# Completion signalling for the final output write-back of a fused ViT block (patch embedding, DoRA attention across images, top-4 mixture of experts)

A Trainium2 kernel in raw Bass, reviewed for correctness before it was run.

## The reference

~~~python
import numpy as np
import jax
import jax.numpy as jnp
def _softmax(x, axis=-1):
    return jax.nn.softmax(x, axis=axis)
def _gelu(x):
    return jax.nn.gelu(x, approximate=True)
def _silu(x):
    return jax.nn.silu(x)
def _sigmoid(x):
    return jax.nn.sigmoid(x)
def _layernorm(x, axis=-1, eps=1e-05):
    m = jnp.mean(x, axis=axis, keepdims=True)
    v = jnp.var(x, axis=axis, keepdims=True)
    return (x - m) / jnp.sqrt(v + eps)
def _scatter_add(tgt, idx, src, axis=0):
    return tgt.at[idx].add(src)
def _segment_sum(src, seg, n):
    return jax.ops.segment_sum(src, seg, n)
kernel_name = 'mk_vit_tower_d1_tok_img1024_r4_f052ff'
def setup_inputs(seed: int=0):
    np.random.seed(seed)
    _w = jnp.asarray
    def _rec_inputs():
        import jax
        import jax.numpy as jnp
        _rk = jax.random.key(seed)
        x = -0.00016672 + 0.999947 * jax.random.normal(jax.random.fold_in(_rk, 1), (16, 3, 96, 96), jnp.float32)
        return x
    x = _rec_inputs()
    def _L0_tok_setup():
        import jax, jax.numpy as jnp
        import numpy as np
        PATCH = 16
        EPS = 1e-05
        def _patchify(x, p):
            B, C, H, W = x.shape
            hp, wp = (H // p, W // p)
            x = x.reshape(B, C, hp, p, wp, p)
            x = x.transpose(0, 2, 4, 1, 3, 5)
            return x.reshape(B, hp * wp, C * p * p)
        key = jax.random.key(seed)
        ks = jax.random.split(key, 6)
        B, C, H = (64, 3, 96)
        E = 256
        P = PATCH
        N = (H // P) ** 2
        D = C * P * P
        x = jax.random.normal(ks[0], (B, C, H, H), dtype=jnp.float32)
        W = jax.random.normal(ks[1], (D, E), dtype=jnp.float32) * (1.0 / np.sqrt(D))
        b = jnp.zeros((E,), dtype=jnp.float32)
        cls_token = jax.random.normal(ks[2], (1, 1, E), dtype=jnp.float32) * 0.02
        pos_embedding = jax.random.normal(ks[3], (1, N + 1, E), dtype=jnp.float32) * 0.02
        gamma = jnp.ones((E,), dtype=jnp.float32)
        beta = jnp.zeros((E,), dtype=jnp.float32)
        return {'x': x, 'W': W, 'b': b, 'cls_token': cls_token, 'pos_embedding': pos_embedding, 'gamma': gamma, 'beta': beta}
    _L0_tok_all = _L0_tok_setup()
    _L0_tok_in = {k: v for k, v in _L0_tok_all.items() if k in ('W', 'b', 'cls_token', 'pos_embedding', 'gamma', 'beta')}
    del _L0_tok_all
    def _L0_attn_setup():
        import jax, jax.numpy as jnp
        import numpy as np
        E = 256
        H = 16
        HD = E // H
        R = 8
        T, B = (512, 2)
        def _dora_linear(x, m, V, A, Bm, b):
            Vu = V + Bm @ A
            W = m / (jnp.linalg.norm(Vu) + 1e-08) * Vu
            return x @ W.T + b
        key = jax.random.key(seed)
        ks = jax.random.split(key, 16)
        query = jax.random.normal(ks[0], (T, B, E), dtype=jnp.float32)
        kk = jax.random.normal(ks[1], (T, B, E), dtype=jnp.float32)
        vv = jax.random.normal(ks[2], (T, B, E), dtype=jnp.float32)
        def make_dora(k1, k2, k3, k4):
            w = jax.random.normal(k1, (E, E), dtype=jnp.float32) * E ** (-0.5)
            m = jnp.linalg.norm(w)
            V = w / m
            A = jax.random.normal(k2, (R, E), dtype=jnp.float32) * E ** (-0.5)
            Bm = jax.random.normal(k3, (E, R), dtype=jnp.float32) * 0.01
            b = jax.random.normal(k4, (E,), dtype=jnp.float32) * 0.01
            return (m, V, A, Bm, b)
        mag_q, dir_q, A_q, B_q, bias_q = make_dora(ks[3], ks[4], ks[5], ks[6])
        mag_v, dir_v, A_v, B_v, bias_v = make_dora(ks[7], ks[8], ks[9], ks[10])
        k_w = jax.random.normal(ks[11], (E, E), dtype=jnp.float32) * E ** (-0.5)
        k_b = jax.random.normal(ks[12], (E,), dtype=jnp.float32) * 0.01
        out_w = jax.random.normal(ks[13], (E, E), dtype=jnp.float32) * E ** (-0.5)
        out_b = jax.random.normal(ks[14], (E,), dtype=jnp.float32) * 0.01
        return dict(query=query, key=kk, value=vv, mag_q=mag_q, dir_q=dir_q, A_q=A_q, B_q=B_q, bias_q=bias_q, mag_v=mag_v, dir_v=dir_v, A_v=A_v, B_v=B_v, bias_v=bias_v, k_w=k_w, k_b=k_b, out_w=out_w, out_b=out_b)
    _L0_attn_all = _L0_attn_setup()
    _L0_attn_in = {k: v for k, v in _L0_attn_all.items() if k in ('key', 'value', 'mag_q', 'dir_q', 'A_q', 'B_q', 'bias_q', 'mag_v', 'dir_v', 'A_v', 'B_v', 'bias_v', 'k_w', 'k_b', 'out_w', 'out_b')}
    del _L0_attn_all
    def _L0_ffn_setup():
        import jax, jax.numpy as jnp
        import numpy as np
        ALPHA = 1.702
        LIMIT = 7.0
        EPS = 1e-05
        E = 16
        K = 4
        def _swiglu(h):
            x_glu = jnp.minimum(h[..., ::2], LIMIT)
            x_lin = jnp.clip(h[..., 1::2], LIMIT, LIMIT)
            return x_glu * jax.nn.sigmoid(ALPHA * x_glu) * (x_lin + 1.0)
        key = jax.random.key(seed)
        ks = jax.random.split(key, 7)
        B, T, H, I = (1, 512, 256, 256)
        x = jax.random.normal(ks[0], (B, T, H), jnp.float32)
        scale = jnp.ones((H,), jnp.float32)
        gate_w = jax.random.normal(ks[1], (E, H), jnp.float32) * 0.02
        gate_b = jnp.zeros((E,), jnp.float32)
        mlp1_w = jax.random.normal(ks[2], (E, 2 * I, H), jnp.float32) * 0.02
        mlp1_b = jax.random.normal(ks[3], (E, 2 * I), jnp.float32) * 0.02
        mlp2_w = jax.random.normal(ks[4], (E, H, I), jnp.float32) * 0.02
        mlp2_b = jax.random.normal(ks[5], (E, H), jnp.float32) * 0.02
        return dict(x=x, scale=scale, gate_w=gate_w, gate_b=gate_b, mlp1_w=mlp1_w, mlp1_b=mlp1_b, mlp2_w=mlp2_w, mlp2_b=mlp2_b)
    _L0_ffn_all = _L0_ffn_setup()
    _L0_ffn_in = {k: v for k, v in _L0_ffn_all.items() if k in ('scale', 'gate_w', 'gate_b', 'mlp1_w', 'mlp1_b', 'mlp2_w', 'mlp2_b')}
    del _L0_ffn_all
    return {'x': x, 'L0_tok_W': _L0_tok_in['W'], 'L0_tok_b': _L0_tok_in['b'], 'L0_tok_cls_token': _L0_tok_in['cls_token'], 'L0_tok_pos_embedding': _L0_tok_in['pos_embedding'], 'L0_tok_gamma': _L0_tok_in['gamma'], 'L0_tok_beta': _L0_tok_in['beta'], 'L0_attn_key': _L0_attn_in['key'], 'L0_attn_value': _L0_attn_in['value'], 'L0_attn_mag_q': _L0_attn_in['mag_q'], 'L0_attn_dir_q': _L0_attn_in['dir_q'], 'L0_attn_A_q': _L0_attn_in['A_q'], 'L0_attn_B_q': _L0_attn_in['B_q'], 'L0_attn_bias_q': _L0_attn_in['bias_q'], 'L0_attn_mag_v': _L0_attn_in['mag_v'], 'L0_attn_dir_v': _L0_attn_in['dir_v'], 'L0_attn_A_v': _L0_attn_in['A_v'], 'L0_attn_B_v': _L0_attn_in['B_v'], 'L0_attn_bias_v': _L0_attn_in['bias_v'], 'L0_attn_k_w': _L0_attn_in['k_w'], 'L0_attn_k_b': _L0_attn_in['k_b'], 'L0_attn_out_w': _L0_attn_in['out_w'], 'L0_attn_out_b': _L0_attn_in['out_b'], 'L0_ffn_scale': _L0_ffn_in['scale'], 'L0_ffn_gate_w': _L0_ffn_in['gate_w'], 'L0_ffn_gate_b': _L0_ffn_in['gate_b'], 'L0_ffn_mlp1_w': _L0_ffn_in['mlp1_w'], 'L0_ffn_mlp1_b': _L0_ffn_in['mlp1_b'], 'L0_ffn_mlp2_w': _L0_ffn_in['mlp2_w'], 'L0_ffn_mlp2_b': _L0_ffn_in['mlp2_b']}
def reference(x, L0_tok_W, L0_tok_b, L0_tok_cls_token, L0_tok_pos_embedding, L0_tok_gamma, L0_tok_beta, L0_attn_key, L0_attn_value, L0_attn_mag_q, L0_attn_dir_q, L0_attn_A_q, L0_attn_B_q, L0_attn_bias_q, L0_attn_mag_v, L0_attn_dir_v, L0_attn_A_v, L0_attn_B_v, L0_attn_bias_v, L0_attn_k_w, L0_attn_k_b, L0_attn_out_w, L0_attn_out_b, L0_ffn_scale, L0_ffn_gate_w, L0_ffn_gate_b, L0_ffn_mlp1_w, L0_ffn_mlp1_b, L0_ffn_mlp2_w, L0_ffn_mlp2_b):
    import jax
    import jax.numpy as jnp
    def _L0_tok_ref(x, W, b, cls_token, pos_embedding, gamma, beta):
        import jax, jax.numpy as jnp
        import numpy as np
        PATCH = 16
        EPS = 1e-05
        def _patchify(x, p):
            B, C, H, W = x.shape
            hp, wp = (H // p, W // p)
            x = x.reshape(B, C, hp, p, wp, p)
            x = x.transpose(0, 2, 4, 1, 3, 5)
            return x.reshape(B, hp * wp, C * p * p)
        B = x.shape[0]
        patches = _patchify(x, PATCH)
        tok = jnp.einsum('bnd,de->bne', patches, W) + b
        cls = jnp.broadcast_to(cls_token, (B, 1, tok.shape[-1]))
        h = jnp.concatenate([cls, tok], axis=1) + pos_embedding
        mu = jnp.mean(h, axis=-1, keepdims=True)
        var = jnp.mean(jnp.square(h - mu), axis=-1, keepdims=True)
        out = (h - mu) * jax.lax.rsqrt(var + EPS) * gamma + beta
        return out
    def _L0_attn_ref(query, key, value, mag_q, dir_q, A_q, B_q, bias_q, mag_v, dir_v, A_v, B_v, bias_v, k_w, k_b, out_w, out_b):
        import jax, jax.numpy as jnp
        import numpy as np
        E = 256
        H = 16
        HD = E // H
        R = 8
        T, B = (512, 2)
        def _dora_linear(x, m, V, A, Bm, b):
            Vu = V + Bm @ A
            W = m / (jnp.linalg.norm(Vu) + 1e-08) * Vu
            return x @ W.T + b
        Tq, Bq, _ = query.shape
        q = _dora_linear(query, mag_q, dir_q, A_q, B_q, bias_q)
        k = query @ k_w.T + k_b
        v = _dora_linear(query, mag_v, dir_v, A_v, B_v, bias_v)
        q = q.reshape(Tq, Bq * H, HD).transpose(1, 0, 2)
        k = k.reshape(Tq, Bq * H, HD).transpose(1, 0, 2)
        v = v.reshape(Tq, Bq * H, HD).transpose(1, 0, 2)
        scale = HD ** (-0.5)
        attn = jnp.einsum('nqd,nkd->nqk', q, k) * scale
        attn = jax.nn.softmax(attn, axis=-1)
        out = jnp.einsum('nqk,nkd->nqd', attn, v)
        out = out.transpose(1, 0, 2).reshape(Tq, Bq, E)
        out = out @ out_w.T + out_b
        return out
    def _L0_ffn_ref(x, scale, gate_w, gate_b, mlp1_w, mlp1_b, mlp2_w, mlp2_b):
        import jax, jax.numpy as jnp
        import numpy as np
        ALPHA = 1.702
        LIMIT = 7.0
        EPS = 1e-05
        E = 16
        K = 4
        def _swiglu(h):
            x_glu = jnp.minimum(h[..., ::2], LIMIT)
            x_lin = jnp.clip(h[..., 1::2], LIMIT, LIMIT)
            return x_glu * jax.nn.sigmoid(ALPHA * x_glu) * (x_lin + 1.0)
        t = x * jax.lax.rsqrt(jnp.mean(x * x, axis=-1, keepdims=True) + EPS) * scale
        g = jnp.einsum('bth,eh->bte', t, gate_w) + gate_b
        vals, idx = jax.lax.top_k(g, K)
        w = jax.nn.softmax(vals, axis=-1)
        route = jnp.sum(jax.nn.one_hot(idx, E, dtype=t.dtype) * w[..., None], axis=-2)
        route_e = jnp.moveaxis(route, -1, 0)
        def step(acc, p):
            w1, b1, w2, b2, r = p
            h = jnp.einsum('bth,ih->bti', t, w1) + b1
            s = _swiglu(h)
            y = jnp.einsum('bti,hi->bth', s, w2) + b2
            return (acc + r[..., None] * y, None)
        acc, _ = jax.lax.scan(step, jnp.zeros_like(x), (mlp1_w, mlp1_b, mlp2_w, mlp2_b, route_e))
        return x + acc
    h = _L0_tok_ref(x, L0_tok_W, L0_tok_b, L0_tok_cls_token, L0_tok_pos_embedding, L0_tok_gamma, L0_tok_beta)
    h = h + _L0_attn_ref(_layernorm(h, axis=-1), L0_attn_key, L0_attn_value, L0_attn_mag_q, L0_attn_dir_q, L0_attn_A_q, L0_attn_B_q, L0_attn_bias_q, L0_attn_mag_v, L0_attn_dir_v, L0_attn_A_v, L0_attn_B_v, L0_attn_bias_v, L0_attn_k_w, L0_attn_k_b, L0_attn_out_w, L0_attn_out_b)
    h = h + _L0_ffn_ref(_layernorm(h, axis=-1), L0_ffn_scale, L0_ffn_gate_w, L0_ffn_gate_b, L0_ffn_mlp1_w, L0_ffn_mlp1_b, L0_ffn_mlp2_w, L0_ffn_mlp2_b)
    return h
_drawn_inputs = setup_inputs
def setup_inputs(seed=0):
    import zlib
    import numpy as np
    out = dict(_drawn_inputs(seed))
    spreads = {'L0_tok_b': (0.0, 0.1),
     'L0_tok_gamma': (1.0, 0.2),
     'L0_tok_beta': (0.0, 0.1),
     'L0_ffn_scale': (1.0, 0.2),
     'L0_ffn_gate_b': (0.0, 0.1)}
    factors = {'L0_attn_bias_q': 8.0,
     'L0_attn_bias_v': 5.076,
     'L0_attn_k_b': 8.0,
     'L0_attn_out_b': 5.802,
     'L0_ffn_mlp1_b': 8.0,
     'L0_ffn_mlp2_b': 8.0}
    for name, (base, spread) in spreads.items():
        noise = np.random.default_rng([zlib.crc32(name.encode()), seed]).standard_normal(out[name].shape)
        drawn = base * np.exp(spread * noise) if base else spread * noise
        out[name] = jnp.asarray(drawn.astype(out[name].dtype))
    for name, factor in factors.items():
        out[name] = (out[name] * factor).astype(out[name].dtype)
    return out
~~~

## The kernel before

This version failed with a semaphore race:

~~~text
SemaphoreRace: SP (I-106) waits for semaphore $168 res_done >= 1, which can be met by DVE (I-1006) (incremented it to 1) and also by Activation (I-436) (incremented it to 3), Activation (I-437) (incremented it to 4): on hardware the wait may pass after either.
~~~

~~~python
import concourse.bass as bass
from concourse import mybir
from contextlib import ExitStack
P = 128
IMGS, CH, SIDE, PATCH = 16, 3, 96, 16
GRID = SIDE // PATCH
POS = GRID * GRID + 1
TOK = POS * IMGS
D_IN = CH * PATCH * PATCH
E = 256
HEADS, HD = 16, 16
RANK = 8
EXPERTS, TOPK, INNER = 16, 4, 256
KC = E // P
KD = D_IN // P
PPT = P // IMGS
HPC = P // HD
TILES = [(t * P, min(P, TOK - t * P)) for t in range((TOK + P - 1) // P)]
NT = len(TILES)
HALF = TOK // 2
ADD_ROWS = POS + 2
EPS = 1e-5
ALPHA, LIMIT = 1.702, 7.0
W1_AT, W2_AT = 0, KC * 2 * INNER
B1_AT = W2_AT + KC * E
W_COLS = B1_AT + 4
UNITS = 4
RING = 4
LAG = 2
def build(nc, x_t, w_tok, add_rows, add_sel, proj, dora, rows, cols, mags, gate, gate_b, b2, experts, consts, out):
    fp32 = mybir.dt.float32
    ALU = mybir.AluOpType
    ACT = mybir.ActivationFunctionType
    AX = mybir.AxisListType.X
    r_dram = nc.dram_tensor("route_scratch", [EXPERTS, TOK], fp32, kind="Internal").ap()
    with ExitStack() as ctx:
        def sb(name, shape):
            return ctx.enter_context(nc.sbuf_tensor(name, shape, fp32))
        def sem(name):
            return ctx.enter_context(nc.semaphore(name))
        xt = sb("xt", [P, KD, TOK])
        wt = sb("wt", [P, KD, E])
        addr = sb("addr", [ADD_ROWS, E])
        addsel = sb("addsel", [ADD_ROWS, TOK])
        pw = sb("pw", [P, 4, KC, E])
        dr = sb("dr", [RANK, 4, E])
        rowb = sb("rowb", [P, 4, E])
        colb = sb("colb", [P, 3, KC])
        mag = sb("mag", [P, 2])
        gw = sb("gw", [P, KC, EXPERTS])
        gb = sb("gb", [1, EXPERTS])
        b2s = sb("b2s", [EXPERTS, E])
        cst = sb("cst", [P, 2 * P + HPC])
        ident, ones, mask = cst[:, 0:P], cst[:, P:2 * P], cst[:, 2 * P:2 * P + HPC]
        phalf = sb("phalf", [P, 2])
        wqv = sb("wqv", [P, 2, KC, E])
        sq = sb("sq", [P, KC * E])
        ss = sb("ss", [P, 2])
        sst = sb("sst", [P, 2])
        nrm = sb("nrm", [P, 2])
        nrme = sb("nrme", [P, 2])
        nrmi = sb("nrmi", [P, 2])
        dsc = sb("dsc", [P, 2])
        st = sb("st", [P, 3, NT, 6])
        mv = sb("mv", [P, 3, NT, 2])
        ve = sb("ve", [P, 3, NT])
        rs = sb("rs", [P, 3, NT])
        hn = sb("hn", [P, NT, E])
        hg = sb("hg", [P, NT, E])
        h1 = sb("h1", [P, NT, E])
        hb = sb("hb", [P, NT, E])
        x2 = sb("x2", [P, NT, E])
        x2t = sb("x2t", [P, KC, TOK])
        qt = sb("qt", [P, KC, TOK])
        kt = sb("kt", [P, KC, TOK])
        qbd = sb("qbd", [P, KC, POS, HPC, IMGS])
        vs = sb("vs", [P, NT, E])
        mx = sb("mx", [P, NT, KC * PPT])
        sd = sb("sd", [P, NT, E])
        ex = sb("ex", [P, NT, E])
        sm = sb("sm", [P, NT, KC * PPT])
        smi = sb("smi", [P, NT, KC * PPT])
        pr = sb("pr", [P, NT, E])
        ptb = sb("ptb", [P, 2, HEADS, PPT, IMGS])
        os_ = sb("os", [P, NT, E])
        ot = sb("ot", [P, KC, TOK])
        h2 = sb("h2", [P, NT, E])
        rq = sb("rq", [P, NT])
        rm = sb("rm", [P, NT])
        re = sb("re", [P, NT])
        rr = sb("rr", [P, NT])
        rsc = sb("rsc", [P, NT])
        tn = sb("tn", [P, NT, E])
        tt = sb("tt", [P, KC, TOK])
        g = sb("g", [P, NT, EXPERTS])
        top = sb("top", [P, NT, 8])
        rep = sb("rep", [P, NT, EXPERTS])
        gmask = sb("gmask", [P, NT, EXPERTS])
        gd = sb("gd", [P, NT, EXPERTS])
        ge = sb("ge", [P, NT, EXPERTS])
        gm = sb("gm", [P, NT, EXPERTS])
        gs = sb("gs", [P, NT])
        gi = sb("gi", [P, NT])
        route = sb("route", [P, NT, EXPERTS])
        rt = sb("rt", [EXPERTS, TOK])
        we = sb("we", [P, 2, W_COLS])
        bl = sb("bl", [P, 2, 2])
        rb = sb("rb", [P, 2, TOK])
        ring = qbd[:, :, :, :, :].rearrange("p c n h q -> p (c n h q)")[:, 0:7 * RING * HALF].rearrange(
            "p (i b n) -> p i b n", i=7, b=RING)
        xg, sg, sr, li, lc, xs, sw = (ring[:, i] for i in range(7))
        res = x2t
        bank = [ctx.enter_context(nc.psum_tensor(f"bank{i}", [P, 512], fp32)) for i in range(8)]
        in_x = [sem(f"in_x{i}") for i in range(2)]
        in_add, in_small, in_proj, in_ffn = sem("in_add"), sem("in_small"), sem("in_proj"), sem("in_ffn")
        w_in = [sem("w_in0"), sem("w_in1")]
        rb_in = [sem("rb_in0"), sem("rb_in1")]
        r_out = sem("r_out")
        y_out = sem("y_out")
        dve_c = sem("dve_chain")
        pool_c = sem("pool_chain")
        half_set = sem("half_set")
        dora_mm, dora_w, dora_sq, dora_sum, dora_tot, dora_nrm, dora_s = (
            sem(n) for n in ("dora_mm", "dora_w", "dora_sq", "dora_sum", "dora_tot", "dora_nrm", "dora_s"))
        emb, var_ready, rstd, hn_done, h1_done = (sem(n) for n in ("emb", "var_ready", "rstd", "hn_done", "h1_done"))
        x2_done, x2t_mm, x2t_done = sem("x2_done"), sem("x2t_mm"), sem("x2t_done")
        qk_mm, qk_done, qbd_done, qbd_pool = sem("qk_mm"), sem("qk_done"), sem("qbd_done"), sem("qbd_pool")
        v_mm, v_done = sem("v_mm"), sem("v_done")
        s_mm, s_sub, s_exp, p_done = sem("s_mm"), sem("s_sub"), sem("s_exp"), sem("p_done")
        pt_mm, pt_act, pt_dve = sem("pt_mm"), sem("pt_act"), sem("pt_dve")
        o_mm, o_done, ot_mm, ot_done = sem("o_mm"), sem("o_done"), sem("ot_mm"), sem("ot_done")
        a_mm, h2_done, tn_done, tt_mm, tt_done = sem("a_mm"), sem("h2_done"), sem("tn_done"), sem("tt_mm"), sem("tt_done")
        g_mm, g_sub, g_exp, r_done, rt_mm, rt_done = (
            sem(n) for n in ("g_mm", "g_sub", "g_exp", "r_done", "rt_mm", "rt_done"))
        b1_plus, up_mm, xg_done, li_done, sg_done, lc_done, sr_done, xs_done, sw_done, down_mm = (
            sem(n) for n in ("b1_plus", "up_mm", "xg_done", "li_done", "sg_done", "lc_done", "sr_done", "xs_done", "sw_done",
                             "down_mm"))
        res_done = sem("res_done")
        def acc(c, hf):
            return bank[4 + 2 * c + hf][:, 0:HALF]
        def slot(s):
            w1 = we[:, s, W1_AT:W2_AT].rearrange("p (k m i) -> p k m i", k=KC, m=4)
            w2 = we[:, s, W2_AT:B1_AT].rearrange("p (k m i) -> p k m i", k=KC, m=KC)
            return w1, w2, we[:, s, B1_AT:W_COLS]
        block = ctx.enter_context(nc.Block())
        @block.sync
        def _(sp):
            xsrc = x_t.rearrange("(k p) n -> p k n", p=P)
            wsrc = w_tok.rearrange("(k p) n -> p k n", p=P)
            for i in range(2):
                ks = slice(i * KD // 2, (i + 1) * KD // 2)
                sp.dma_start(wt[:, ks, :], wsrc[:, ks, :]).then_inc(in_x[i], 16)
                sp.dma_start(xt[:, ks, :], xsrc[:, ks, :]).then_inc(in_x[i], 16)
            sp.dma_start(pw[:, :, :, :], proj.rearrange("m (k p) n -> p m k n", p=P)).then_inc(in_proj, 16)
            def load_expert(e, s):
                sp.dma_start(we[:, s, :], experts[bass.ds(e, 1), :, :].rearrange("a p n -> (a p) n")).then_inc(w_in[s], 16)
            def load_route(e, s):
                sp.dma_start(rb[:, s, :], r_dram[bass.ds(e, 1), :].to_broadcast([P, TOK])).then_inc(rb_in[s], 16)
            for s in range(2):
                load_expert(s, s)
            sp.wait_ge(rt_done, NT)
            sp.dma_start(r_dram[:, :], rt[:, :]).then_inc(r_out, 16)
            sp.wait_ge(r_out, 16)
            for s in range(2):
                load_route(s, s)
            with sp.Fori(1, EXPERTS // 2) as i:
                for s in range(2):
                    sp.wait_ge(down_mm, (i - 1) * (2 * UNITS) + UNITS * (s + 1))
                    load_expert(i * 2 + s, s)
                    load_route(i * 2 + s, s)
            for hf in range(2):
                sp.wait_ge(res_done, hf + 1)
                sp.dma_start(out.rearrange("(k p) n -> p k n", p=P)[:, :, hf * HALF:(hf + 1) * HALF],
                             res[:, :, hf * HALF:(hf + 1) * HALF]).then_inc(y_out, 16)
            sp.wait_ge(y_out, 32)
        @block.gpsimd
        def _(pool):
            n = [0]
            def link(ins):
                n[0] += 1
                ins.then_inc(pool_c, 1)
                pool.wait_ge(pool_c, n[0])
            nc.gpsimd.memset(phalf[:, 0:1], -0.5)
            nc.gpsimd.memset(phalf[:, 1:2], 0.5).then_inc(half_set, 1)
            pool.wait_ge(half_set, 1)
            def inv_root(ln, t, rows_):
                nc.gpsimd.tensor_tensor(rs[0:rows_, ln, t:t + 1], ve[0:rows_, ln, t:t + 1], phalf[0:rows_, 0:1],
                                        ALU.pow).then_inc(rstd, 1)
            for t, (_, n_) in enumerate(TILES):
                pool.wait_ge(var_ready, t + 1)
                inv_root(0, t, n_)
                if t == 0:
                    pool.wait_ge(in_small, 16 * 8)
                pool.wait_ge(hn_done, t + 1)
                link(nc.gpsimd.tensor_tensor(hg[0:n_, t, :], hn[0:n_, t, :], rowb[0:n_, 0, :], ALU.mult))
                nc.gpsimd.tensor_tensor(h1[0:n_, t, :], hg[0:n_, t, :], rowb[0:n_, 1, :], ALU.add).then_inc(h1_done, 1)
            for t, (_, n_) in enumerate(TILES):
                pool.wait_ge(var_ready, NT + t + 1)
                inv_root(1, t, n_)
            pool.wait_ge(dora_tot, 1)
            nc.gpsimd.tensor_tensor(nrm[:, :], sst[:, :], phalf[:, 1:2].to_broadcast([P, 2]), ALU.pow).then_inc(dora_nrm, 1)
            pool.wait_ge(h1_done, NT)
            for t, (_, n_) in enumerate(TILES):
                ins = nc.gpsimd.tensor_tensor(hb[0:n_, t, :], h1[0:n_, t, :], rowb[0:n_, 3, :], ALU.add)
            ins.then_inc(qbd_pool, 1)
            for t, (_, n_) in enumerate(TILES):
                pool.wait_ge(var_ready, 2 * NT + 2 * t + 1)
                inv_root(2, t, n_)
                pool.wait_ge(var_ready, 2 * NT + 2 * t + 2)
                nc.gpsimd.tensor_tensor(rr[0:n_, t:t + 1], re[0:n_, t:t + 1], phalf[0:n_, 0:1], ALU.pow).then_inc(rstd, 1)
            def unit(at, u):
                b, s, hf = u % RING, u // UNITS, u % 2
                if u % UNITS == 0:
                    pool.wait_ge(rb_in[s], (at + 1) * 16)
                pool.wait_ge(sg_done, at * (2 * UNITS) + u + 1)
                nc.gpsimd.tensor_tensor(sr[:, b, :], sg[:, b, :], rb[:, s, hf * HALF:(hf + 1) * HALF],
                                        ALU.mult).then_inc(sr_done, 1)
                nc.gpsimd.tensor_scalar(lc[:, b, :], li[:, b, :], LIMIT + 1, LIMIT + 1, ALU.max, ALU.min).then_inc(lc_done, 1)
            with pool.Fori(0, EXPERTS // 2) as i:
                for u in range(2 * UNITS):
                    unit(i, u)
        @block.scalar
        def _(act):
            for dst, src in ((addr, add_rows), (addsel, add_sel)):
                act.dma_start(dst[:, :], src).then_inc(in_add, 16)
            act.dma_start(cst[:, :], consts).then_inc(in_small, 16)
            act.dma_start(dr[:, :, :], dora).then_inc(in_small, 16)
            act.dma_start(mag[:, :], mags.to_broadcast([P, 2])).then_inc(in_small, 16)
            act.dma_start(rowb[:, :, :], rows.rearrange("(a m) n -> a m n", a=1).to_broadcast([P, 4, E])).then_inc(in_small, 16)
            act.dma_start(colb[:, :, :], cols).then_inc(in_small, 16)
            act.dma_start(gw[:, :, :], gate).then_inc(in_small, 16)
            act.dma_start(gb[:, :], gate_b).then_inc(in_small, 16)
            act.dma_start(b2s[:, :], b2).then_inc(in_small, 16)
            for m in range(2):
                act.wait_ge(dora_w, m + 1)
                if m:
                    act.wait_ge(dora_sq, 1)
                nc.scalar.activation(sq[:, :], wqv[:, m, :, :].rearrange("p k n -> p (k n)"), ACT.Square,
                                     accum_out=ss[:, m:m + 1]).then_inc(dora_sq, 1)
            act.wait_ge(in_small, 16 * 8)
            for t, (at, n_) in enumerate(TILES):
                act.wait_ge(x2t_mm, t + 1)
                nc.scalar.copy(x2t[:, :, at:at + n_], bank[2 + t % 2][:, 0:KC * n_].rearrange("p (k n) -> p k n", k=KC)
                               ).then_inc(x2t_done, 1)
            act.wait_ge(dora_s, 1)
            for hf in range(2):
                for c in range(KC):
                    u = KC * hf + c
                    a, b = hf * HALF, (hf + 1) * HALF
                    act.wait_ge(qk_mm, u + 1)
                    nc.scalar.activation(qt[:, c, a:b], bank[4 + 2 * (u % 2)][:, 0:HALF], ACT.Identity,
                                         bias=colb[:, 0, c:c + 1], scale=dsc[:, 0:1])
                    nc.scalar.activation(kt[:, c, a:b], bank[5 + 2 * (u % 2)][:, 0:HALF], ACT.Identity,
                                         bias=colb[:, 1, c:c + 1]).then_inc(qk_done, 1)
            for t, (at, n_) in enumerate(TILES):
                w = KC * (n_ // IMGS) * IMGS
                act.wait_ge(s_sub, t + 1)
                nc.scalar.activation(ex[:, t, 0:w], sd[:, t, 0:w], ACT.Exp, scale=HD ** -0.5).then_inc(s_exp, 1)
            for t, (at, n_) in enumerate(TILES):
                act.wait_ge(pt_mm, t + 1)
                if t >= 2:
                    act.wait_ge(o_mm, t - 1)
                for j in range(PPT // 2, PPT):
                    if j < n_ // IMGS:
                        ins = nc.scalar.activation(
                            ptb[0:n_, t % 2, :, j, :], bank[t % 2][0:n_, 0:E].rearrange("p (h q) -> p h q", h=HEADS),
                            ACT.Copy, scale=mask[0:n_, j:j + 1])
                ins.then_inc(pt_act, 1)
                if t:
                    act.wait_ge(o_mm, t)
                    m_ = TILES[t - 1][1]
                    nc.scalar.copy(os_[0:m_, t - 1, :], bank[2 + (t - 1) % 2][0:m_, 0:E]).then_inc(o_done, 1)
            act.wait_ge(o_mm, NT)
            m_ = TILES[NT - 1][1]
            nc.scalar.copy(os_[0:m_, NT - 1, :], bank[2 + (NT - 1) % 2][0:m_, 0:E]).then_inc(o_done, 1)
            for t, (at, n_) in enumerate(TILES):
                act.wait_ge(ot_mm, t + 1)
                nc.scalar.copy(ot[:, :, at:at + n_], bank[4 + t % 2][:, 0:KC * n_].rearrange("p (k n) -> p k n", k=KC)
                               ).then_inc(ot_done, 1)
            for t, (at, n_) in enumerate(TILES):
                act.wait_ge(tt_mm, t + 1)
                for c in range(KC):
                    ins = nc.scalar.activation(tt[:, c, at:at + n_], bank[2 + t % 2][:, c * n_:(c + 1) * n_], ACT.Copy,
                                               scale=colb[:, 2, c:c + 1])
                ins.then_inc(tt_done, 1)
            for t, (at, n_) in enumerate(TILES):
                act.wait_ge(g_sub, t + 1)
                nc.scalar.activation(ge[0:n_, t, :], gd[0:n_, t, :], ACT.Exp).then_inc(g_exp, 1)
            for t, (at, n_) in enumerate(TILES):
                act.wait_ge(rt_mm, t + 1)
                nc.scalar.copy(rt[:, at:at + n_], bank[2 + t % 2][0:EXPERTS, 0:n_]).then_inc(rt_done, 1)
            def unit(at, u):
                b, s, j = u % RING, u // UNITS, (u % UNITS) // 2
                if u % UNITS == 0:
                    act.wait_ge(b1_plus, at * 2 + s + 1)
                act.wait_ge(up_mm, at * (2 * UNITS) + u + 1)
                nc.scalar.activation(li[:, b, :], bank[2 * (u % 2) + 1][:, 0:HALF], ACT.Identity,
                                     bias=bl[:, s, j:j + 1]).then_inc(li_done, 1)
                act.wait_ge(xg_done, at * (2 * UNITS) + u + 1)
                nc.scalar.activation(sg[:, b, :], xg[:, b, :], ACT.Sigmoid, scale=ALPHA).then_inc(sg_done, 1)
            with act.Fori(0, EXPERTS // 2) as i:
                for u in range(2 * UNITS):
                    unit(i, u)
            act.wait_ge(down_mm, EXPERTS * UNITS)
            for hf in range(2):
                nc.scalar.copy(res[:, 1, hf * HALF:(hf + 1) * HALF], acc(1, hf)).then_inc(res_done, 1)
        @block.vector
        def _(dve):
            n = [0]
            def link(ins):
                n[0] += 1
                ins.then_inc(dve_c, 1)
                dve.wait_ge(dve_c, n[0])
            dve.wait_ge(in_proj, 16)
            for m in range(2):
                dve.wait_ge(dora_mm, m + 1)
                nc.vector.tensor_tensor(wqv[:, m, :, :], pw[:, m, :, :],
                                        bank[4 + m][:, 0:KC * E].rearrange("p (k n) -> p k n", k=KC),
                                        ALU.add).then_inc(dora_w, 1)
            def stats(ln, t, rows_, src):
                link(nc.vector.bn_stats(st[0:rows_, ln, t, :], src))
                link(nc.vector.bn_aggr(mv[0:rows_, ln, t, :], st[0:rows_, ln, t, :]))
                nc.vector.tensor_scalar_add(ve[0:rows_, ln, t:t + 1], mv[0:rows_, ln, t, 1:2], EPS).then_inc(var_ready, 1)
            def norm(ln, t, rows_, dst, src, done):
                dve.wait_ge(rstd, ln * NT + t + 1)
                nc.vector.tensor_scalar(dst[0:rows_, t, :], src, mv[0:rows_, ln, t, 0:1], rs[0:rows_, ln, t:t + 1],
                                        ALU.subtract, ALU.mult).then_inc(done, 1)
            for t in range(NT + 1):
                if t < NT:
                    dve.wait_ge(emb, t + 1)
                    stats(0, t, TILES[t][1], bank[t % 2][0:TILES[t][1], 0:E])
                if t:
                    norm(0, t - 1, TILES[t - 1][1], hn, bank[(t - 1) % 2][0:TILES[t - 1][1], 0:E], hn_done)
            for t in range(NT + 1):
                if t < NT:
                    dve.wait_ge(h1_done, t + 1)
                    stats(1, t, TILES[t][1], h1[0:TILES[t][1], t, :])
                if t:
                    norm(1, t - 1, TILES[t - 1][1], x2, h1[0:TILES[t - 1][1], t - 1, :], x2_done)
            dve.wait_ge(dora_sum, 1)
            nc.vector.tensor_copy(sst[:, :], bank[6][:, 0:2]).then_inc(dora_tot, 1)
            dve.wait_ge(dora_nrm, 1)
            link(nc.vector.tensor_scalar_add(nrme[:, :], nrm[:, :], 1e-8))
            link(nc.vector.reciprocal(nrmi[:, :], nrme[:, :]))
            nc.vector.tensor_tensor(dsc[:, :], nrmi[:, :], mag[:, :], ALU.mult).then_inc(dora_s, 1)
            dve.wait_ge(dora_s, 1)
            for t, (_, n_) in enumerate(TILES):
                dve.wait_ge(v_mm, t + 1)
                nc.vector.scalar_tensor_tensor(out=vs[0:n_, t, :], in0=bank[t % 2][0:n_, 0:E], scalar=dsc[0:n_, 1:2],
                                               in1=rowb[0:n_, 2, :], op0=ALU.mult, op1=ALU.add).then_inc(v_done, 1)
            dve.wait_ge(qk_done, 2 * KC)
            for c in range(KC):
                for j in range(HPC):
                    ins = nc.vector.tensor_scalar(qbd[:, c, :, j, :], qt[:, c, :].rearrange("p (n q) -> p n q", q=IMGS),
                                                  mask[:, j:j + 1], None, ALU.mult)
            ins.then_inc(qbd_done, 1)
            for t in range(NT + 1):
                if t < NT:
                    gn = KC * (TILES[t][1] // IMGS)
                    sc = bank[4 + t % 2][:, 0:gn * IMGS].rearrange("p (g k) -> p g k", k=IMGS)
                    dve.wait_ge(s_mm, t + 1)
                    link(nc.vector.tensor_reduce(mx[:, t, 0:gn], sc, AX, ALU.max))
                    nc.vector.tensor_tensor(sd[:, t, 0:gn * IMGS].rearrange("p (g k) -> p g k", k=IMGS), sc,
                                            mx[:, t, 0:gn].unsqueeze(2).to_broadcast([P, gn, IMGS]),
                                            ALU.subtract).then_inc(s_sub, 1)
                if t:
                    gn = KC * (TILES[t - 1][1] // IMGS)
                    e3 = ex[:, t - 1, 0:gn * IMGS].rearrange("p (g k) -> p g k", k=IMGS)
                    dve.wait_ge(s_exp, t)
                    link(nc.vector.tensor_reduce(sm[:, t - 1, 0:gn], e3, AX, ALU.add))
                    link(nc.vector.reciprocal(smi[:, t - 1, 0:gn], sm[:, t - 1, 0:gn]))
                    nc.vector.tensor_tensor(pr[:, t - 1, 0:gn * IMGS].rearrange("p (g k) -> p g k", k=IMGS), e3,
                                            smi[:, t - 1, 0:gn].unsqueeze(2).to_broadcast([P, gn, IMGS]),
                                            ALU.mult).then_inc(p_done, 1)
            for t, (_, n_) in enumerate(TILES):
                dve.wait_ge(pt_act, t + 1)
                if t >= 2:
                    dve.wait_ge(o_mm, t - 1)
                for j in range(PPT // 2):
                    if j < n_ // IMGS:
                        ins = nc.vector.tensor_scalar(
                            ptb[0:n_, t % 2, :, j, :], bank[t % 2][0:n_, 0:E].rearrange("p (h q) -> p h q", h=HEADS),
                            mask[0:n_, j:j + 1], None, ALU.mult)
                ins.then_inc(pt_dve, 1)
            dve.wait_ge(qbd_pool, 1)
            for t, (_, n_) in enumerate(TILES):
                dve.wait_ge(a_mm, t + 1)
                nc.vector.tensor_tensor(h2[0:n_, t, :], bank[t % 2][0:n_, 0:E], hb[0:n_, t, :], ALU.add).then_inc(h2_done, 1)
                dve.wait_ge(h2_done, t + 1)
                stats(2, t, n_, h2[0:n_, t, :])
                raise_ = 2 * NT + 2 * t
                dve.wait_ge(rstd, raise_ + 1)
                one = slice(t, t + 1)
                link(nc.vector.tensor_tensor(rq[0:n_, one], rs[0:n_, 2, one], rs[0:n_, 2, one], ALU.mult))
                link(nc.vector.tensor_tensor(rm[0:n_, one], rq[0:n_, one], mv[0:n_, 2, t, 1:2], ALU.mult))
                nc.vector.tensor_scalar_add(re[0:n_, one], rm[0:n_, one], EPS).then_inc(var_ready, 1)
                dve.wait_ge(rstd, raise_ + 2)
                link(nc.vector.tensor_tensor(rsc[0:n_, one], rs[0:n_, 2, one], rr[0:n_, one], ALU.mult))
                nc.vector.tensor_scalar(tn[0:n_, t, :], h2[0:n_, t, :], mv[0:n_, 2, t, 0:1], rsc[0:n_, one],
                                        ALU.subtract, ALU.mult).then_inc(tn_done, 1)
            for t, (_, n_) in enumerate(TILES):
                dve.wait_ge(g_mm, t + 1)
                link(nc.vector.tensor_copy(g[0:n_, t, :], bank[t % 2][0:n_, 0:EXPERTS]))
                link(nc.vector.max(top[0:n_, t, :], g[0:n_, t, :]))
                nc.vector.tensor_scalar(gd[0:n_, t, :], g[0:n_, t, :], top[0:n_, t, 0:1], None,
                                        ALU.subtract).then_inc(g_sub, 1)
                link(nc.vector.memset(top[0:n_, t, TOPK:8], -3.0e38))
                link(nc.vector.match_replace(rep[0:n_, t, :], top[0:n_, t, :], g[0:n_, t, :], 3.0e38))
                link(nc.vector.tensor_single_scalar(gmask[0:n_, t, :], rep[0:n_, t, :], 2.9e38, ALU.is_ge))
                dve.wait_ge(g_exp, t + 1)
                link(nc.vector.tensor_tensor(gm[0:n_, t, :], ge[0:n_, t, :], gmask[0:n_, t, :], ALU.mult))
                link(nc.vector.tensor_reduce(gs[0:n_, t:t + 1], gm[0:n_, t, :], AX, ALU.add))
                link(nc.vector.reciprocal(gi[0:n_, t:t + 1], gs[0:n_, t:t + 1]))
                nc.vector.tensor_scalar(route[0:n_, t, :], gm[0:n_, t, :], gi[0:n_, t:t + 1], None,
                                        ALU.mult).then_inc(r_done, 1)
            def first(at, u):
                b, s, j = u % RING, u // UNITS, (u % UNITS) // 2
                _, _, b1 = slot(s)
                if u % UNITS == 0:
                    dve.wait_ge(w_in[s], (at + 1) * 16)
                    nc.vector.tensor_scalar_add(bl[:, s, :], b1[:, 2:4], 1.0).then_inc(b1_plus, 1)
                dve.wait_ge(up_mm, at * (2 * UNITS) + u + 1)
                nc.vector.tensor_scalar(xg[:, b, :], bank[2 * (u % 2)][:, 0:HALF], b1[:, j:j + 1], LIMIT,
                                        ALU.add, ALU.min).then_inc(xg_done, 1)
            def second(at, u):
                b = u % RING
                dve.wait_ge(sr_done, at * (2 * UNITS) + u + 1)
                nc.vector.tensor_tensor(xs[:, b, :], xg[:, b, :], sr[:, b, :], ALU.mult).then_inc(xs_done, 1)
                dve.wait_ge(xs_done, at * (2 * UNITS) + u + 1)
                dve.wait_ge(lc_done, at * (2 * UNITS) + u + 1)
                if isinstance(at, int):
                    if u >= RING:
                        dve.wait_ge(down_mm, at * (2 * UNITS) + u + 1 - RING)
                else:
                    dve.wait_ge(down_mm, at * (2 * UNITS) + u + 1 - RING)
                nc.vector.tensor_tensor(sw[:, b, :], xs[:, b, :], lc[:, b, :], ALU.mult).then_inc(sw_done, 1)
            for u in range(2 * UNITS):
                first(0, u)
                if u:
                    second(0, u - 1)
            with dve.Fori(1, EXPERTS // 2) as i:
                for u in range(2 * UNITS):
                    first(i, u)
                    second(i - 1 if u == 0 else i, (u - 1) % (2 * UNITS))
            second(EXPERTS // 2 - 1, 2 * UNITS - 1)
            dve.wait_ge(down_mm, EXPERTS * UNITS)
            for hf in range(2):
                nc.vector.tensor_copy(res[:, 0, hf * HALF:(hf + 1) * HALF], acc(0, hf)).then_inc(res_done, 1)
        @block.tensor
        def _(pe):
            mm = nc.tensor.matmul
            pe.wait_ge(in_small, 16 * 8)
            for m in range(2):
                for k in range(KC):
                    ins = mm(bank[4 + m][:, k * E:(k + 1) * E], dr[:, 2 * m, k * P:(k + 1) * P], dr[:, 2 * m + 1, :],
                             start=(k == 0), stop=True, skip_group_check=True)
                ins.then_inc(dora_mm, 1)
            pe.wait_ge(in_add, 32)
            for t, (at, n_) in enumerate(TILES):
                if t >= 2:
                    pe.wait_ge(hn_done, t - 1)
                o = bank[t % 2][0:n_, 0:E]
                mm(o, addsel[:, at:at + n_], addr[:, :], start=True, stop=False)
                for k in range(KD):
                    if t == 0 and k % (KD // 2) == 0:
                        pe.wait_ge(in_x[k // (KD // 2)], 32)
                    ins = mm(o, xt[:, k, at:at + n_], wt[:, k, :], start=False, stop=(k == KD - 1))
                ins.then_inc(emb, 1)
            pe.wait_ge(dora_sq, 2)
            mm(bank[6][:, 0:2], ones, ss[:, :], start=True, stop=True).then_inc(dora_sum, 1)
            def turn(dst, src, n_, done):
                for c in range(KC):
                    ins = nc.tensor.transpose(dst[:, c * n_:(c + 1) * n_], src[:, c * P:(c + 1) * P], ident[0:n_, 0:n_])
                ins.then_inc(done, 1)
            for t, (at, n_) in enumerate(TILES):
                pe.wait_ge(x2_done, t + 1)
                if t >= 2:
                    pe.wait_ge(x2t_done, t - 1)
                turn(bank[2 + t % 2], x2[0:n_, t, :], n_, x2t_mm)
            pe.wait_ge(x2t_done, NT)
            pe.wait_ge(dora_tot, 1)
            for hf in range(2):
                for c in range(KC):
                    u = KC * hf + c
                    if u >= 2:
                        pe.wait_ge(qk_done, u - 1)
                    for w, o in ((wqv[:, 0], bank[4 + 2 * (u % 2)]), (pw[:, 2], bank[5 + 2 * (u % 2)])):
                        for k in range(KC):
                            ins = mm(o[:, 0:HALF], w[:, k, c * P:(c + 1) * P], x2t[:, k, hf * HALF:(hf + 1) * HALF],
                                     start=(k == 0), stop=(k == KC - 1))
                    ins.then_inc(qk_mm, 1)
            for t, (at, n_) in enumerate(TILES):
                if t >= 2:
                    pe.wait_ge(v_done, t - 1)
                for k in range(KC):
                    ins = mm(bank[t % 2][0:n_, 0:E], x2t[:, k, at:at + n_], wqv[:, 1, k, :], start=(k == 0),
                             stop=(k == KC - 1))
                ins.then_inc(v_mm, 1)
            pe.wait_ge(qbd_done, 1)
            for t, (at, n_) in enumerate(TILES):
                if t >= 2:
                    pe.wait_ge(s_sub, t - 1)
                pn = n_ // IMGS
                for c in range(KC):
                    for j in range(pn):
                        pos = t * PPT + j
                        o = (c * pn + j) * IMGS
                        ins = mm(bank[4 + t % 2][:, o:o + IMGS], qbd[:, c, pos, :, :].rearrange("p h q -> p (h q)"),
                                 kt[:, c, pos * IMGS:(pos + 1) * IMGS], start=True, stop=True)
                ins.then_inc(s_mm, 1)
            def turn_p(t):
                n_ = TILES[t][1]
                pe.wait_ge(p_done, t + 1)
                if t >= 2:
                    pe.wait_ge(pt_dve, t - 1)
                for c in range(KC):
                    ins = nc.tensor.transpose(bank[t % 2][0:n_, c * P:(c + 1) * P], pr[:, t, c * n_:(c + 1) * n_], ident)
                ins.then_inc(pt_mm, 1)
            pe.wait_ge(v_done, NT)
            turn_p(0)
            for t, (at, n_) in enumerate(TILES):
                if t + 1 < NT:
                    turn_p(t + 1)
                pe.wait_ge(pt_act, t + 1)
                pe.wait_ge(pt_dve, t + 1)
                if t >= 2:
                    pe.wait_ge(o_done, t - 1)
                for h in range(HEADS):
                    ins = mm(bank[2 + t % 2][0:n_, h * HD:(h + 1) * HD],
                             ptb[0:n_, t % 2, h, 0:n_ // IMGS, :].rearrange("p n q -> p (n q)"),
                             vs[0:n_, t, h * HD:(h + 1) * HD], start=True, stop=True)
                ins.then_inc(o_mm, 1)
            for t, (at, n_) in enumerate(TILES):
                pe.wait_ge(o_done, t + 1)
                if t >= 2:
                    pe.wait_ge(ot_done, t - 1)
                turn(bank[4 + t % 2], os_[0:n_, t, :], n_, ot_mm)
            for t, (at, n_) in enumerate(TILES):
                pe.wait_ge(ot_done, t + 1)
                if t >= 2:
                    pe.wait_ge(h2_done, t - 1)
                for k in range(KC):
                    ins = mm(bank[t % 2][0:n_, 0:E], ot[:, k, at:at + n_], pw[:, 3, k, :], start=(k == 0),
                             stop=(k == KC - 1))
                ins.then_inc(a_mm, 1)
            for t, (at, n_) in enumerate(TILES):
                pe.wait_ge(tn_done, t + 1)
                if t >= 2:
                    pe.wait_ge(tt_done, t - 1)
                turn(bank[2 + t % 2], tn[0:n_, t, :], n_, tt_mm)
            pe.wait_ge(tt_done, NT)
            for t, (at, n_) in enumerate(TILES):
                if t >= 2:
                    pe.wait_ge(r_done, t - 1)
                o = bank[t % 2][0:n_, 0:EXPERTS]
                for k in range(KC):
                    mm(o, tt[:, k, at:at + n_], gw[:, k, :], start=(k == 0), stop=False)
                mm(o, ones[0:1, 0:n_], gb[:, :], start=False, stop=True).then_inc(g_mm, 1)
            for t, (at, n_) in enumerate(TILES):
                pe.wait_ge(r_done, t + 1)
                if t >= 2:
                    pe.wait_ge(rt_done, t - 1)
                nc.tensor.transpose(bank[2 + t % 2][0:EXPERTS, 0:n_], route[0:n_, t, :], ident[0:n_, 0:n_]
                                    ).then_inc(rt_mm, 1)
            pe.wait_ge(rt_done, NT)
            for c in range(KC):
                for hf in range(2):
                    lo, hi = hf * HALF, (hf + 1) * HALF
                    mm(acc(c, hf), b2s[:, c * P:(c + 1) * P], rt[:, lo:hi], start=True, stop=False)
                    for t, (at, n_) in enumerate(TILES):
                        a, b = max(at, lo), min(at + n_, hi)
                        if a < b:
                            mm(acc(c, hf)[:, a - lo:b - lo], h2[0:n_, t, c * P:(c + 1) * P], ident[0:n_, a - at:b - at],
                               start=False, stop=False)
            def up(at, u):
                s, j, hf = u // UNITS, (u % UNITS) // 2, u % 2
                w1, _, _ = slot(s)
                if u % UNITS == 0:
                    pe.wait_ge(w_in[s], (at + 1) * 16)
                if not isinstance(at, int) or at * 2 * UNITS + u >= 2:
                    pe.wait_ge(xg_done, at * (2 * UNITS) + u - 1)
                    pe.wait_ge(li_done, at * (2 * UNITS) + u - 1)
                for m in range(2):
                    for k in range(KC):
                        ins = mm(bank[2 * (u % 2) + m][:, 0:HALF], w1[:, k, 2 * m + j, :],
                                 tt[:, k, hf * HALF:(hf + 1) * HALF], start=(k == 0), stop=(k == KC - 1))
                ins.then_inc(up_mm, 1)
            def down(at, u, last=False):
                s, j, hf, b = u // UNITS, (u % UNITS) // 2, u % 2, u % RING
                _, w2, _ = slot(s)
                pe.wait_ge(sw_done, at * (2 * UNITS) + u + 1)
                for c in range(KC):
                    ins = mm(acc(c, hf), w2[:, j, c, :], sw[:, b, :], start=False, stop=last)
                ins.then_inc(down_mm, 1)
            for u in range(LAG):
                up(0, u)
            with pe.Fori(0, EXPERTS // 2 - 1) as i:
                for u in range(2 * UNITS):
                    down(i, u)
                    if u + LAG < 2 * UNITS:
                        up(i, u + LAG)
                    else:
                        up(i + 1, u + LAG - 2 * UNITS)
            for u in range(2 * UNITS):
                down(EXPERTS // 2 - 1, u, u >= 2 * UNITS - 2)
                if u + LAG < 2 * UNITS:
                    up(EXPERTS // 2 - 1, u + LAG)
def kernel(**inputs):
    import numpy as np
    import concourse.bacc as bacc
    from concourse import mybir as mb
    from concourse.bass_utils import run_bass_kernel_spmd as run
    a = {k: np.asarray(v) for k, v in inputs.items()}
    f = np.float32
    x = a["x"].reshape(IMGS, CH, GRID, PATCH, GRID, PATCH).transpose(1, 3, 5, 2, 4, 0).reshape(D_IN, TOK - IMGS)
    x_t = np.concatenate([np.zeros((D_IN, IMGS), f), x], axis=1)
    add_rows = np.concatenate([a["L0_tok_pos_embedding"][0], a["L0_tok_b"][None], a["L0_tok_cls_token"][0]])
    sel = np.zeros((ADD_ROWS, TOK), f)
    for p in range(POS):
        sel[p, p * IMGS:(p + 1) * IMGS] = 1
    sel[POS, IMGS:] = 1
    sel[POS + 1, :IMGS] = 1
    def col(v):
        return v.reshape(KC, P).T
    w1 = a["L0_ffn_mlp1_w"].reshape(EXPERTS, INNER, 2, KC, P).transpose(0, 4, 3, 2, 1).reshape(EXPERTS, P, -1)
    w2 = a["L0_ffn_mlp2_w"].reshape(EXPERTS, E, KC, P).transpose(0, 3, 2, 1).reshape(EXPERTS, P, -1)
    b1 = a["L0_ffn_mlp1_b"].reshape(EXPERTS, KC, P, 2).transpose(0, 2, 3, 1).reshape(EXPERTS, P, 4)
    consts = np.zeros((P, 2 * P + HPC), f)
    consts[:, :P] = np.eye(P)
    consts[:, P:2 * P] = 1
    consts[np.arange(P), 2 * P + np.arange(P) // HD] = 1
    arrays = {
        "x_t": x_t, "w_tok": a["L0_tok_W"], "add_rows": add_rows, "add_sel": sel,
        "proj": np.stack([a["L0_attn_dir_q"].T, a["L0_attn_dir_v"].T, a["L0_attn_k_w"].T, a["L0_attn_out_w"].T]),
        "dora": np.stack([a["L0_attn_A_q"], a["L0_attn_B_q"].T, a["L0_attn_A_v"], a["L0_attn_B_v"].T], axis=1),
        "rows": np.stack([a["L0_tok_gamma"], a["L0_tok_beta"], a["L0_attn_bias_v"], a["L0_attn_out_b"]]),
        "cols": np.stack([col(a["L0_attn_bias_q"]), col(a["L0_attn_k_b"]), col(a["L0_ffn_scale"])], axis=1),
        "mags": np.stack([a["L0_attn_mag_q"], a["L0_attn_mag_v"]]).reshape(1, 2),
        "gate": a["L0_ffn_gate_w"].T.reshape(KC, P, EXPERTS).transpose(1, 0, 2),
        "gate_b": a["L0_ffn_gate_b"].reshape(1, EXPERTS), "b2": a["L0_ffn_mlp2_b"],
        "experts": np.concatenate([w1, w2, b1], axis=2), "consts": consts,
    }
    arrays = {k: np.ascontiguousarray(v) for k, v in arrays.items()}
    nc = bacc.Bacc("TRN2", target_bir_lowering=False, num_devices=1)
    args = [nc.dram_tensor(f"in_{k}", v.shape, mb.dt.from_np(v.dtype), kind="ExternalInput").ap()
            for k, v in arrays.items()]
    out = nc.dram_tensor("out", [E, TOK], mb.dt.float32, kind="ExternalOutput").ap()
    build(nc, *args, out)
    r = run(nc, [{f"in_{k}": v for k, v in arrays.items()}], core_ids=[0])
    return r.results[0]["out"].reshape(E, POS, IMGS).transpose(2, 1, 0).copy()
~~~

## The change

The kernel runs one ViT tower layer in raw Bass: patch embedding with layer norm, attention across the 16 images at each position, and a 16-expert SwiGLU FFN accumulated in four PSUM banks. At the end, VectorE evacuates channel chunk 0 and ScalarE evacuates chunk 1 into `res`, and SyncE stores each token half. The change gives each evacuating engine its own semaphore, `res_dve` and `res_act`. SyncE waits for both before each half's DMA, so each wait can be met by one known increment only.

~~~diff
--- before.py
+++ after.py
@@ -134,9 +134,9 @@
             sem(n) for n in ("g_mm", "g_sub", "g_exp", "r_done", "rt_mm", "rt_done"))
         b1_plus, up_mm, xg_done, li_done, sg_done, lc_done, sr_done, xs_done, sw_done, down_mm = (
             sem(n) for n in ("b1_plus", "up_mm", "xg_done", "li_done", "sg_done", "lc_done", "sr_done", "xs_done", "sw_done",
                              "down_mm"))
-        res_done = sem("res_done")
+        res_dve, res_act = sem("res_dve"), sem("res_act")
         def acc(c, hf):
             return bank[4 + 2 * c + hf][:, 0:HALF]
         def slot(s):
             w1 = we[:, s, W1_AT:W2_AT].rearrange("p (k m i) -> p k m i", k=KC, m=4)
@@ -168,9 +168,10 @@
                     sp.wait_ge(down_mm, (i - 1) * (2 * UNITS) + UNITS * (s + 1))
                     load_expert(i * 2 + s, s)
                     load_route(i * 2 + s, s)
             for hf in range(2):
-                sp.wait_ge(res_done, hf + 1)
+                sp.wait_ge(res_dve, hf + 1)
+                sp.wait_ge(res_act, hf + 1)
                 sp.dma_start(out.rearrange("(k p) n -> p k n", p=P)[:, :, hf * HALF:(hf + 1) * HALF],
                              res[:, :, hf * HALF:(hf + 1) * HALF]).then_inc(y_out, 16)
             sp.wait_ge(y_out, 32)
         @block.gpsimd
@@ -302,9 +303,9 @@
                 for u in range(2 * UNITS):
                     unit(i, u)
             act.wait_ge(down_mm, EXPERTS * UNITS)
             for hf in range(2):
-                nc.scalar.copy(res[:, 1, hf * HALF:(hf + 1) * HALF], acc(1, hf)).then_inc(res_done, 1)
+                nc.scalar.copy(res[:, 1, hf * HALF:(hf + 1) * HALF], acc(1, hf)).then_inc(res_act, 1)
         @block.vector
         def _(dve):
             n = [0]
             def link(ins):
@@ -444,9 +445,9 @@
                     second(i - 1 if u == 0 else i, (u - 1) % (2 * UNITS))
             second(EXPERTS // 2 - 1, 2 * UNITS - 1)
             dve.wait_ge(down_mm, EXPERTS * UNITS)
             for hf in range(2):
-                nc.vector.tensor_copy(res[:, 0, hf * HALF:(hf + 1) * HALF], acc(0, hf)).then_inc(res_done, 1)
+                nc.vector.tensor_copy(res[:, 0, hf * HALF:(hf + 1) * HALF], acc(0, hf)).then_inc(res_dve, 1)
         @block.tensor
         def _(pe):
             mm = nc.tensor.matmul
             pe.wait_ge(in_small, 16 * 8)
~~~

## The check

The check is the build for the chip, then a run in the instruction-level simulator with its race detector on. The run must end, and the outputs must be finite and agree with the reference within bounds. The ways it can end:

A. it passes
B. a data race: two accesses to the same memory (SBUF, PSUM or DRAM) that nothing orders, a PSUM bank conflict among them
C. a semaphore race: a wait that different increments can meet, or an increment or clear that is not ordered with a wait and can change what the wait sees
D. deadlock or hang: instructions wait on each other for ever, whether the build finds the cycle, the simulator stops, or the run times out
E. NaN or inf turns up in an output or on the way
F. wrong values: finite, but they differ from the reference by more than the check allows
G. a read of memory that was never written or still holds another tile's data, or an access out of bounds
H. the build refuses the kernel: no space, an operand or instruction that the hardware rules do not allow, or a check of the builder such as low-precision accumulation
I. the chip stops the program with an error

## The review, before the run

**Changed semaphores.** `res_dve` is raised only by the two VectorE copies and `res_act` only by the two ScalarE copies. SyncE waits for `hf + 1` on both, so values 1 and 2 each name one instruction per engine. The earlier ambiguity is gone. Half 0's DMA reads columns 0–295 while the engines may be writing 296–591, which is disjoint. `y_out` gets 2 × 16 and is waited at 32.

**Final evacuation.** Both engines wait `down_mm >= EXPERTS * UNITS` = 64, and PE makes 8 × 8 = 64 increments. VectorE reads banks 4 and 5 and ScalarE reads 6 and 7, so no bank is shared. `res` aliases `x2t`, whose last readers (the V matmuls) are far upstream.

**Other semaphores.** Compute semaphores each have one incrementing engine. `in_x`, `in_add` and `in_small` are waited at their full totals of 32, 32 and 128. A new DMA on `w_in[s]` or `rb_in[s]` is issued only after `down_mm` reaches `(i - 1) * 8 + 4 * (s + 1)`. That point follows every consumer's wait on the previous load.

**Expert rings.** PE issues `up(u)` after `down(u-2)`, so slot `u % 4` of `xg`, `li`, `sg`, `sr` and `lc` is rewritten only after unit `u-4` was consumed. `sw` is guarded by `down_mm >= at*8 + u + 1 - RING`. `up` waits for both readers of its banks, `xg_done` and `li_done`. The ring needs 7·4·296 = 8288 elements and `qbd` has 9472. No deadlock appears: `up(i+1, 0)` needs a load released by `down(i, 3)`, which PE has already issued.

**PSUM reuse.** Banks 0/1, 2/3 and 4–7 change phase behind waits that include `hn_done`, `x2t_done`, `dora_tot`, `qbd_done`, `v_done`, `pt_dve`, `o_done`, `ot_done`, `h2_done`, `tt_done`, `r_done` and `rt_done`. ScalarE and VectorE both read `bank[t % 2]` for `ptb`, but VectorE waits `pt_act`. In `acc`, one `start=True` covers all 296 columns and every later matmul accumulates.

**Layouts.** Tokens are position-major (37 × 16 = 592). Patch order, `add_sel`, transposed DoRA weights, block-diagonal `qbd` and `ptb`, interleaved `w1`/`b1`, `w2` and the last 80-row tile all match the reference. Top-4 selection and the softmax match. The linear branch clips to 8 after its bias gains 1, also as in the reference.

**Residual of the FFN (least trusted).** The reference ends `_L0_ffn_ref` with `return x + acc`, and its `x` is the argument `_layernorm(h, axis=-1)`. The caller then forms `h = h + _L0_ffn_ref(...)`. The required output is therefore `h2 + layernorm(h2) + experts`.

The kernel seeds `acc(c, hf)` with `mm(acc(c, hf), b2s[...], rt[:, lo:hi], ...)` and then `mm(..., h2[0:n_, t, c * P:(c + 1) * P], ident[...], ...)`. After that only `down` adds to it, and `res` is a plain copy of `acc`. No instruction adds the normalised `h2`.

`tn` is close to that tensor: it is layernorm times `rr`, which is near 1. It is used only for the transpose into `tt`, and `tt` feeds only the gate and `up`. Neither `h2` nor `hb` carries the term, and the host packing and final reshape do not add it.

The missing tensor has unit variance per token. `h2` is itself of order 1 (gamma near 1 plus attention), and the expert sum is roughly 0.5. The error is therefore of order 1 on most elements, far outside any rounding tolerance. All values stay finite.

The earlier version's reported fault sat at the output wait, so a value comparison may never have been reached to expose this.

**Build and unwritten reads.** The change adds one semaphore and one wait; buffers, shapes and operands are unchanged. Partial tiles are read only over rows and columns that were written.

A 4%, B 3%, C 3%, D 1%, E 1%, F 86%, G 1%, H 1%, I 0%.
Forecast: F.

## The result

The version gave wrong values.

~~~text
output 0 (16, 37, 256): relative error 4.663e-01 (under 2e-2 is asked for); farthest at (0, 27, 102): -5.750601291656494 for -11.006525993347168
~~~

## The repair

A later version passed the same check. Against the failing version:

~~~diff
--- before.py
+++ after.py
@@ -85,6 +85,8 @@
         os_ = sb("os", [P, NT, E])
         ot = sb("ot", [P, KC, TOK])
         h2 = sb("h2", [P, NT, E])
+        ln = hn
+        hx = hg
         rq = sb("rq", [P, NT])
         rm = sb("rm", [P, NT])
         re = sb("re", [P, NT])
@@ -129,7 +131,7 @@
         s_mm, s_sub, s_exp, p_done = sem("s_mm"), sem("s_sub"), sem("s_exp"), sem("p_done")
         pt_mm, pt_act, pt_dve = sem("pt_mm"), sem("pt_act"), sem("pt_dve")
         o_mm, o_done, ot_mm, ot_done = sem("o_mm"), sem("o_done"), sem("ot_mm"), sem("ot_done")
-        a_mm, h2_done, tn_done, tt_mm, tt_done = sem("a_mm"), sem("h2_done"), sem("tn_done"), sem("tt_mm"), sem("tt_done")
+        a_mm, h2_done, hx_done, tn_done, tt_mm, tt_done = sem("a_mm"), sem("h2_done"), sem("hx_done"), sem("tn_done"), sem("tt_mm"), sem("tt_done")
         g_mm, g_sub, g_exp, r_done, rt_mm, rt_done = (
             sem(n) for n in ("g_mm", "g_sub", "g_exp", "r_done", "rt_mm", "rt_done"))
         b1_plus, up_mm, xg_done, li_done, sg_done, lc_done, sr_done, xs_done, sw_done, down_mm = (
@@ -184,8 +186,8 @@
             nc.gpsimd.memset(phalf[:, 0:1], -0.5)
             nc.gpsimd.memset(phalf[:, 1:2], 0.5).then_inc(half_set, 1)
             pool.wait_ge(half_set, 1)
-            def inv_root(ln, t, rows_):
-                nc.gpsimd.tensor_tensor(rs[0:rows_, ln, t:t + 1], ve[0:rows_, ln, t:t + 1], phalf[0:rows_, 0:1],
+            def inv_root(l, t, rows_):
+                nc.gpsimd.tensor_tensor(rs[0:rows_, l, t:t + 1], ve[0:rows_, l, t:t + 1], phalf[0:rows_, 0:1],
                                         ALU.pow).then_inc(rstd, 1)
             for t, (_, n_) in enumerate(TILES):
                 pool.wait_ge(var_ready, t + 1)
@@ -209,6 +211,11 @@
                 inv_root(2, t, n_)
                 pool.wait_ge(var_ready, 2 * NT + 2 * t + 2)
                 nc.gpsimd.tensor_tensor(rr[0:n_, t:t + 1], re[0:n_, t:t + 1], phalf[0:n_, 0:1], ALU.pow).then_inc(rstd, 1)
+            for t, (_, n_) in enumerate(TILES):
+                pool.wait_ge(rstd, 2 * NT + 2 * t + 1)
+                link(nc.gpsimd.tensor_scalar(ln[0:n_, t, :], h2[0:n_, t, :], mv[0:n_, 2, t, 0:1], rs[0:n_, 2, t:t + 1],
+                                             ALU.subtract, ALU.mult))
+                nc.gpsimd.tensor_tensor(hx[0:n_, t, :], h2[0:n_, t, :], ln[0:n_, t, :], ALU.add).then_inc(hx_done, 1)
             def unit(at, u):
                 b, s, hf = u % RING, u // UNITS, u % 2
                 if u % UNITS == 0:
@@ -564,6 +571,7 @@
                 nc.tensor.transpose(bank[2 + t % 2][0:EXPERTS, 0:n_], route[0:n_, t, :], ident[0:n_, 0:n_]
                                     ).then_inc(rt_mm, 1)
             pe.wait_ge(rt_done, NT)
+            pe.wait_ge(hx_done, NT)
             for c in range(KC):
                 for hf in range(2):
                     lo, hi = hf * HALF, (hf + 1) * HALF
@@ -571,7 +579,7 @@
                     for t, (at, n_) in enumerate(TILES):
                         a, b = max(at, lo), min(at + n_, hi)
                         if a < b:
-                            mm(acc(c, hf)[:, a - lo:b - lo], h2[0:n_, t, c * P:(c + 1) * P], ident[0:n_, a - at:b - at],
+                            mm(acc(c, hf)[:, a - lo:b - lo], hx[0:n_, t, c * P:(c + 1) * P], ident[0:n_, a - at:b - at],
                                start=False, stop=False)
             def up(at, u):
                 s, j, hf = u // UNITS, (u % UNITS) // 2, u % 2
~~~

## Which parts matter

Each of these was run through the same check:

- the repair without its part at lines 187 to 188 (from `def inv_root(ln, t, rows_):`) of the failing version: passed the check
- the repair without its part at lines 212 to 212 (from `def unit(at, u):`) of the failing version: deadlocked ("DeadlockException: Deadlock detected! / simulate(): machine quiescent with 50 timeline(s) still parked — deadlock: /   core 0 I-1389: parked on DeviceAcquire { device: Engine { engine: PE, component: WAIT_STAGE }, role: OTHER, parts: DeviceParts { mask: 65535, mode: 0 } }")
- the repair without its part at lines 567 to 567 (from `for c in range(KC):`) of the failing version: failed with a data race ("RaceCondition: Single-core race (core 0) / READ(hg) without proper synchronization with prior op WRITE(hg) which is Pool instruction #45, but this READ is only synchronized with Pool instructions through #43. / Prior Instruction I-189 :  PL TensorTensor wait:S[pool_chain]>=6 out=[dt.float32@hg_set:[[1280, 128], [1, 256]]] in=[dt.float32@h2_set:[[1280, 128], [1, 256]], dt.float32@hn_set:[[1280, 128], [1, 256]]] op=AluOpType.add  update:S[hx_done]++1")
- only the part of the repair at lines 88 to 88 (from `rq = sb("rq", [P, NT])`) of the failing version: gave wrong values, as before
- only the part of the repair at lines 132 to 132 (from `a_mm, h2_done, tn_done, tt_mm, tt_done = sem("a_mm"), sem("h2_done"), `) of the failing version: gave wrong values, as before
- only the part of the repair at lines 187 to 188 (from `def inv_root(ln, t, rows_):`) of the failing version: gave wrong values, as before

## Why

**The fault.** The reference's `_L0_ffn_ref` ends with `return x + acc`. Its `x` is the argument `_layernorm(h, axis=-1)`, not `h`. The caller then adds the result to `h`, so the required output is `h2 + layernorm(h2) + experts`.

The kernel starts each `acc(c, hf)` with the routed second bias, `mm(acc(c, hf), b2s[:, c * P:(c + 1) * P], rt[:, lo:hi], start=True, stop=False)`. It then adds `h2[0:n_, t, c * P:(c + 1) * P]` through a slice of `ident`. After that only `down` adds to the banks, and the final copies move `acc` to `res` unchanged. The sum is therefore `h2 + experts`, and the normalised tensor is missing.

`tn` does not supply it. It is transposed into `tt`, which feeds only the gate and `up`.

**How the message arises.** At (0, 27, 102) the kernel gives -5.7506 and the reference -11.0065, a gap of about -5.256. The gap has the sign of the value, as a missing normalised copy of a strongly negative `h2` would. The missing tensor has about unit variance per token, which fits a relative error of 4.663e-01. All values are finite, and no order between instructions is involved.

**The change under review.** Splitting `res_done` into `res_dve` and `res_act` did not cause this. The seed lines are the same in the version before, which stopped at the semaphore race. With that race gone, this run went on to the value comparison.

**What removes it.**
- Pool computes `ln` as `(h2 - mean) * rs`, then `hx = h2 + ln`, and raises `hx_done` once per tile.
- The seed matmul reads `hx` in place of `h2`.
- PE waits `pe.wait_ge(hx_done, NT)` before seeding.

This is a cure: the missing term now enters the accumulator.

**What the runs of parts show.**
- Without the Pool loop the kernel deadlocks. The message places the block at PE's wait stage without naming the semaphore; by the code, the wait that holds PE is `pe.wait_ge(hx_done, NT)`, after the `rt_done` wait and before the seeds. The only increments of `hx_done` were in the loop left out, so nothing can release PE.
- Without PE's wait there is a race on `hg`, the storage behind `hx`. The named Pool write waits `pool_chain>=6`. With NT = 5, the first Pool loop makes five links, so the sixth is the `ln` of tile 0 and the write is the `hx` add of that tile. `rt_done` does not order PE behind it.
- Without the rename of `inv_root`'s parameter to `l` the check passes. The parameter only shadows the new name `ln`, so the rename has nothing to do with the fault.
- The aliases alone, the semaphore declaration alone and the rename alone each leave the values wrong.

The aliases `ln = hn` and `hx = hg` and the `hx_done` declaration serve the new code. `hn` and `hg` are free by then: the last reader of `hg` is Pool's own `h1` add, and the last reader of `hn` is Pool's own multiply.

**Not settled.** Leaving out only the change of the matmul operand was not run. By the code, `hx` would then be computed and never read, and the old error would stay. The exact definition of the relative error is not shown.

## On a chip

It would do the same harm on a chip: every instruction carries out what is written, and the output lacks `layernorm(h2)` with no error raised. This rests on the kernel's code against the reference and on the simulator's value comparison; no chip run is shown.

## The review in hindsight

The review was right, and it named the exact cause. The deciding step was to follow the argument rather than the name: it read `return x + acc` together with the call on `_layernorm(h, axis=-1)` and wrote that the required output is "`h2 + layernorm(h2) + experts`". It then listed everything that enters `acc`, found only the bias seed, `h2` and `down`, and closed the remaining escapes: `tn` goes only into `tt`, and neither `h2`, `hb` nor the host code carries the term.

It also judged correctly that the earlier fault at the output wait may have kept a value comparison from being reached.

One small flaw: the size given for the expert sum, "roughly 0.5", was stated without being worked out. The forecast did not depend on it.

## What to carry to other kernels

When a reference composes blocks, write out the whole output as a sum of terms, using the argument actually passed at each call. Here the residual inside the inner function was the normalised tensor, and the outer residual came on top of it. Then tick each term against what enters the accumulator.

A repair of a synchronisation fault does not vouch for the values: a version that stopped at a race may never have been compared. When a new producer is put before an accumulation, add the consumer's wait with it, since the run without that wait raced.
